# First full version of a two-layer graph kernel: hand-synchronised five-engine program with score pass, bit-packed adjacency and decayed-neighbour pass

A Trainium2 kernel in raw Bass, reviewed for correctness before it was run.

## The reference

~~~python
import numpy as np
import jax
import jax.numpy as jnp
def _softmax(x, axis=-1):
    return jax.nn.softmax(x, axis=axis)
def _gelu(x):
    return jax.nn.gelu(x, approximate=True)
def _silu(x):
    return jax.nn.silu(x)
def _sigmoid(x):
    return jax.nn.sigmoid(x)
def _layernorm(x, axis=-1, eps=1e-05):
    m = jnp.mean(x, axis=axis, keepdims=True)
    v = jnp.var(x, axis=axis, keepdims=True)
    return (x - m) / jnp.sqrt(v + eps)
def _scatter_add(tgt, idx, src, axis=0):
    return tgt.at[idx].add(src)
def _segment_sum(src, seg, n):
    return jax.ops.segment_sum(src, seg, n)
kernel_name = 'mk_adj_resnorm_d2_adj_r2_983db1'
def setup_inputs(seed: int=0):
    np.random.seed(seed)
    _w = jnp.asarray
    def _rec_inputs():
        import jax
        import jax.numpy as jnp
        _gk = jax.random.key(seed)
        x = -9.806e-05 + 1 * jax.random.normal(jax.random.fold_in(_gk, 1), (4096, 64), jnp.float32)
        _a = jax.random.bernoulli(jax.random.fold_in(_gk, 2), 0.000488281, (4096, 4096))
        _af = _a.astype(jnp.float32)
        adj = _af
        return (x, adj)
    x, adj = _rec_inputs()
    def _L0_gnn_setup():
        import jax, jax.numpy as jnp
        import numpy as np
        N = 4096
        D = 64
        key = jax.random.key(seed)
        ks = jax.random.split(key, 13)
        s = 0.05
        return {'object_features': jax.random.normal(ks[0], (N, D), dtype=jnp.float32), 'relationship_features': jax.random.normal(ks[1], (N, D), dtype=jnp.float32), 'adjacency_matrix': (jax.random.uniform(ks[2], (N, N)) < 0.05).astype(jnp.float32), 'W_obj': jax.random.normal(ks[3], (D, D), dtype=jnp.float32) * s, 'b_obj': jax.random.normal(ks[4], (D,), dtype=jnp.float32) * s, 'W_nobj': jax.random.normal(ks[5], (D, D), dtype=jnp.float32) * s, 'b_nobj': jax.random.normal(ks[6], (D,), dtype=jnp.float32) * s, 'W_rel': jax.random.normal(ks[7], (D, D), dtype=jnp.float32) * s, 'b_rel': jax.random.normal(ks[8], (D,), dtype=jnp.float32) * s, 'W_skip': jax.random.normal(ks[9], (D, D), dtype=jnp.float32) * s, 'b_skip': jax.random.normal(ks[10], (D,), dtype=jnp.float32) * s, 'Wa_w': jax.random.normal(ks[11], (2 * D, 1), dtype=jnp.float32) * s, 'Wa_b': jax.random.normal(ks[12], (1,), dtype=jnp.float32) * s}
    _L0_gnn_all = _L0_gnn_setup()
    _L0_gnn_in = {k: v for k, v in _L0_gnn_all.items() if k in ('relationship_features', 'W_obj', 'b_obj', 'W_nobj', 'b_nobj', 'W_rel', 'b_rel', 'W_skip', 'b_skip', 'Wa_w', 'Wa_b')}
    del _L0_gnn_all
    def _L1_gnn_setup():
        import jax, jax.numpy as jnp
        import numpy as np
        N, D_IN, D_OUT = (4096, 64, 64)
        MAX_NEIGH = 100
        DECAY = 0.5
        key = jax.random.key(seed)
        k1, k2, k3, k4 = jax.random.split(key, 4)
        stdv = 1.0 / np.sqrt(D_OUT)
        inputs = {'input': jax.random.normal(k1, (N, D_IN), dtype=jnp.float32), 'adj': jax.random.randint(k2, (N, N), 0, 2).astype(jnp.float32), 'weight': jax.random.uniform(k3, (D_IN, D_OUT), minval=-stdv, maxval=stdv, dtype=jnp.float32), 'bias': jax.random.uniform(k4, (D_OUT,), minval=-stdv, maxval=stdv, dtype=jnp.float32)}
        return inputs
    _L1_gnn_all = _L1_gnn_setup()
    _L1_gnn_in = {k: v for k, v in _L1_gnn_all.items() if k in ('weight', 'bias')}
    del _L1_gnn_all
    return {'x': x, 'adj': adj, 'L0_gnn_relationship_features': _L0_gnn_in['relationship_features'], 'L0_gnn_W_obj': _L0_gnn_in['W_obj'], 'L0_gnn_b_obj': _L0_gnn_in['b_obj'], 'L0_gnn_W_nobj': _L0_gnn_in['W_nobj'], 'L0_gnn_b_nobj': _L0_gnn_in['b_nobj'], 'L0_gnn_W_rel': _L0_gnn_in['W_rel'], 'L0_gnn_b_rel': _L0_gnn_in['b_rel'], 'L0_gnn_W_skip': _L0_gnn_in['W_skip'], 'L0_gnn_b_skip': _L0_gnn_in['b_skip'], 'L0_gnn_Wa_w': _L0_gnn_in['Wa_w'], 'L0_gnn_Wa_b': _L0_gnn_in['Wa_b'], 'L1_gnn_weight': _L1_gnn_in['weight'], 'L1_gnn_bias': _L1_gnn_in['bias']}
def reference(x, adj, L0_gnn_relationship_features, L0_gnn_W_obj, L0_gnn_b_obj, L0_gnn_W_nobj, L0_gnn_b_nobj, L0_gnn_W_rel, L0_gnn_b_rel, L0_gnn_W_skip, L0_gnn_b_skip, L0_gnn_Wa_w, L0_gnn_Wa_b, L1_gnn_weight, L1_gnn_bias):
    import jax
    import jax.numpy as jnp
    def _L0_gnn_ref(object_features, relationship_features, adjacency_matrix, W_obj, b_obj, W_nobj, b_nobj, W_rel, b_rel, W_skip, b_skip, Wa_w, Wa_b):
        import jax, jax.numpy as jnp
        import numpy as np
        N = 4096
        D = 64
        x, r, A = (object_features, relationship_features, adjacency_matrix)
        d = x.shape[1]
        msgs_obj = x @ W_obj + b_obj
        msgs_nbr = A.T @ (x @ W_nobj + b_nobj)
        msgs_rel = r @ W_rel + b_rel
        aggregated = msgs_obj + msgs_nbr + msgs_rel
        sx = x @ Wa_w[:d]
        sr = r @ Wa_w[d:]
        scores = (sx + sr.T + Wa_b) * A
        attention = jax.nn.softmax(scores, axis=1)
        attn_agg = jnp.einsum('ij,ik->ik', attention, aggregated)
        return x @ W_skip + b_skip + attn_agg
    def _L1_gnn_ref(input, adj, weight, bias):
        import jax, jax.numpy as jnp
        import numpy as np
        N, D_IN, D_OUT = (4096, 64, 64)
        MAX_NEIGH = 100
        DECAY = 0.5
        support = input @ weight
        mask = (adj != 0).astype(support.dtype)
        rank = jnp.cumsum(mask, axis=1)
        deg = rank[:, -1:]
        k = jnp.minimum(deg, float(MAX_NEIGH))
        pos = rank - (deg - k)
        w = mask * jnp.where(pos > 0, DECAY ** (k - pos), 0.0)
        out = w @ support + bias
        return out
    x = _layernorm(x + _L0_gnn_ref(x, L0_gnn_relationship_features, adj, L0_gnn_W_obj, L0_gnn_b_obj, L0_gnn_W_nobj, L0_gnn_b_nobj, L0_gnn_W_rel, L0_gnn_b_rel, L0_gnn_W_skip, L0_gnn_b_skip, L0_gnn_Wa_w, L0_gnn_Wa_b), axis=-1)
    x = _layernorm(x + _L1_gnn_ref(x, adj, L1_gnn_weight, L1_gnn_bias), axis=-1)
    return x
_drawn_inputs = setup_inputs
def setup_inputs(seed=0):
    import zlib
    import numpy as np
    out = dict(_drawn_inputs(seed))
    spreads = {}
    factors = {}
    for name, (base, spread) in spreads.items():
        noise = np.random.default_rng([zlib.crc32(name.encode()), seed]).standard_normal(out[name].shape)
        drawn = base * np.exp(spread * noise) if base else spread * noise
        out[name] = jnp.asarray(drawn.astype(out[name].dtype))
    for name, factor in factors.items():
        out[name] = (out[name] * factor).astype(out[name].dtype)
    return out
~~~

## The kernel

A first version; none has passed the check yet.

The kernel reads the 4096×4096 adjacency once. From it, it forms the softmax row sums, accumulates A.T @ (x W_nobj + b) in four PSUM banks, and packs four row tiles of A into bits of a u16 buffer. The second layer unpacks those bits and turns a running count from the right edge into a power-of-two weight through the bf16 bit pattern. It then multiplies by support split into hi/mid/lo bf16 parts. Rolled loops on each engine are joined by monotonic semaphores, with double-buffered `zb` and `tb` banks and four score slots.

~~~python
from contextlib import ExitStack
import concourse.bass as bass
from concourse import mybir
from concourse.alu_op_type import AluOpType as ALU
N, D, P = 4096, 64, 128
TILES = N // P
GT = 4
GROUPS = TILES // GT
QB = 8
UNITS = TILES // QB
QC = QB * P
ZC = 512
GW = GT * P
PAIRS = GROUPS // 2
PT = 2 * GT
MAX_NEIGH = 100
EPS = 1e-5
STEP = 128.0
OWN = 16384.0
SHIFT = 2.0 ** (127 - MAX_NEIGH)
ON = 2.0
WCOLS = 2 * D + 2
def build(nc, x, adj, rel, W_obj, b_obj, W_nobj, b_nobj, W_rel, b_rel, W_skip, b_skip, Wa_w, Wa_b,
          W_l1, b_l1, out):
    fp32, bf16, u16 = mybir.dt.float32, mybir.dt.bfloat16, mybir.dt.uint16
    ACT = mybir.ActivationFunctionType
    AX = mybir.AxisListType.X
    es = ExitStack()
    with es:
        def sb(name, shape, dt):
            return es.enter_context(nc.sbuf_tensor(name, shape, dt))
        def sem(name):
            return es.enter_context(nc.semaphore(name))
        packed = sb("packed", [P, GROUPS, TILES, P], u16)
        area_a = sb("area_a", [P, UNITS, GT, QC], fp32)
        stage = area_a[:, :, :, :].rearrange("p u t c -> p (u t c)").bitcast(u16).rearrange(
            "p (a b t c) -> p a b t c", a=2, b=TILES, t=GT)
        stage_bf = area_a[:, :, :, :].rearrange("p u t c -> p (u t c)").bitcast(bf16).rearrange(
            "p (a b i) -> p a b i", a=2, b=TILES)
        area_p = sb("area_p", [P, GT * QC], fp32)
        scores = area_p[:, :].rearrange("p (t c) -> p t c", t=GT)
        xr = area_p[:, :].rearrange("p (t c) -> p t c", t=TILES)
        x1 = area_p[:, 0:TILES * D].rearrange("p (t d) -> p t d", t=TILES)
        x1b = area_p[:, TILES * D:2 * TILES * D].rearrange("p (t d) -> p t d", t=TILES)
        area_y = sb("area_y", [P, TILES, D], fp32)
        base = sb("base", [P, TILES, D], fp32)
        parts = sb("parts", [P, TILES, 3 * D], bf16)
        area_z = sb("area_z", [P, 2, N], bf16)
        z_cols, z_rows = area_z[:, 0, :], area_z[:, 1, :]
        weights = area_z[:, 0, 0:2 * 2 * GW].bitcast(u16).rearrange("p (a s i) -> p a s i", a=2, s=2)
        weights_bf = area_z[:, 0, 0:2 * 2 * GW].rearrange("p (a s i) -> p a s i", a=2, s=2)
        x1t = area_z[0:D, 1, 0:2 * QC].bitcast(fp32)
        xrt = sb("xrt", [P, 2, GW], fp32)
        tmp_a = xrt[:, 0, :].rearrange("p (t d) -> p t d", t=QB)
        tmp_b = xrt[:, 1, :].rearrange("p (t d) -> p t d", t=QB)
        supp = sb("supp", [P, QB, D], fp32)
        rest = sb("rest", [P, QB, D], fp32)
        rest_y = sb("rest_y", [P, GT, D], fp32)
        identf = sb("identf", [P, P], fp32)
        ident = sb("ident", [P, GT, P], bf16)
        upto = sb("upto", [P, P], bf16)
        beyond = sb("beyond", [P, P], bf16)
        w_all = sb("w_all", [P, WCOLS], fp32)
        w_agg = sb("w_agg", [P, D], fp32)
        w_l1 = sb("w_l1", [D, D], fp32)
        bias = sb("bias", [P, 6, D], fp32)
        wab = sb("wab", [P, 1], fp32)
        floor = sb("floor", [P, 1], fp32)
        cs = sb("cs", [P, 2, TILES], fp32)
        cs_rest = sb("cs_rest", [P, 2, TILES], fp32)
        cs_parts = sb("cs_parts", [P, 2, TILES, 6], bf16)
        top = sb("top", [P, GT, 2], fp32)
        negmax = sb("negmax", [P, TILES, UNITS], fp32)
        sums = sb("sums", [P, TILES, UNITS], fp32)
        small = sb("small", [P, 8, TILES], fp32)
        share = sb("share", [P, TILES, UNITS], fp32)
        ln = sb("ln", [P, 8, QB], fp32)
        acc = [es.enter_context(nc.psum_tensor(f"acc{i}", [P, 512], fp32)) for i in range(4)]
        zb = [es.enter_context(nc.psum_tensor(f"zb{i}", [P, 512], fp32)) for i in range(2)]
        tb = [es.enter_context(nc.psum_tensor(f"tb{i}", [P, 512], fp32)) for i in range(2)]
        xr_loaded, w_loaded, zeroed = sem("xr_loaded"), sem("w_loaded"), sem("zeroed")
        consts = sem("consts")
        a_loaded = [sem(f"a_loaded{q}") for q in range(UNITS)]
        xrt_ready, xrt_saved, proj_ready, proj_saved = sem("xrt_ready"), sem("xrt_saved"), sem("proj_ready"), sem("proj_saved")
        skip_ready, cs_ready, zt_ready, zt_saved = sem("skip_ready"), sem("cs_ready"), sem("zt_ready"), sem("zt_saved")
        y_saved, y_split = sem("y_saved"), sem("y_split")
        z_ready, z_free = sem("z_ready"), sem("z_free")
        t_ready, t_free = sem("t_ready"), sem("t_free")
        unit_read = sem("unit_read")
        max_ready, p_free = sem("max_ready"), sem("p_free")
        share_in, share_out = sem("share_in"), sem("share_out")
        var_ready, std_ready = sem("var_ready"), sem("std_ready")
        x1_ready, x1t_ready, x1t_saved = sem("x1_ready"), sem("x1t_ready"), sem("x1t_saved")
        s_ready, s_saved, s_split = sem("s_ready"), sem("s_saved"), sem("s_split")
        x1b_ready = sem("x1b_ready")
        staged = sem("staged")
        v_ready, w_ready, w_used = sem("v_ready"), sem("w_ready"), sem("w_used")
        acc_free = sem("acc_free")
        out_ready, out_done = sem("out_ready"), sem("out_done")
        dve_done, pool_done = sem("dve_done"), sem("pool_done")
        adj_v = adj.rearrange("(g t p) c -> p g t c", t=GT, p=P)
        x_v = x.rearrange("(t p) d -> p t d", p=P)
        r_v = rel.rearrange("(t p) d -> p t d", p=P)
        out_v = out.rearrange("(t p) d -> p t d", p=P)
        def block_t(q, t, b):
            v = area_a[:, q, t, b * P:(b + 1) * P].bitcast(bf16)
            return v.rearrange("p (c h) -> p c h", h=2)[:, :, 1]
        block = es.enter_context(nc.Block())
        @block.sync
        def _(sp):
            sp.dma_start(xr[:, :, 0:D], x_v).then_inc(xr_loaded, 16)
            sp.dma_start(xr[:, :, D:2 * D], r_v).then_inc(xr_loaded, 16)
            for q in range(UNITS):
                sp.dma_start(area_a[:, q, :, :], adj_v[:, 0, :, q * QC:(q + 1) * QC]).then_inc(a_loaded[q], 16)
            with sp.Fori(1, GROUPS) as g:
                for q in range(UNITS):
                    sp.wait_ge(unit_read, g * UNITS + (q + 1 - UNITS))
                    sp.wait_ge(z_free, (g * UNITS + (q + 1 - UNITS)) * QB + 2)
                    sp.dma_start(area_a[:, q, :, :], adj_v[:, bass.ds(g, 1), :, q * QC:(q + 1) * QC].rearrange("p g t c -> p (g t) c")).then_inc(a_loaded[q], 16)
            with sp.Fori(0, PAIRS) as g:
                sp.wait_ge(out_ready, g + 1)
                sp.dma_start(out_v[:, bass.ds(g * PT, PT), :], x1b[:, bass.ds(g * PT, PT), :]).then_inc(out_done, 16)
            sp.wait_ge(out_done, 16 * PAIRS)
        @block.gpsimd
        def _(pool):
            count = [0]
            def link(ins):
                count[0] += 1
                ins.then_inc(pool_done, 1)
                pool.wait_ge(pool_done, count[0])
            nc.gpsimd.memset(w_all[:], 0.0).then_inc(zeroed, 1)
            nc.gpsimd.memset(identf[:], 0.0)
            for t in range(GT):
                nc.gpsimd.memset(ident[:, t, :], 0.0)
            nc.gpsimd.memset(floor[:], STEP * (MAX_NEIGH + 1) - OWN)
            nc.gpsimd.memset(upto[:], -STEP / ON)
            link(nc.gpsimd.memset(beyond[:], -STEP / ON))
            def diagonal(tile, fill):
                return nc.gpsimd.affine_select(out=tile, in_=tile, compare_op=ALU.not_equal, fill=fill, base=0,
                                               pattern=[[-1, P]], channel_multiplier=1)
            diagonal(identf[:, :], 1.0)
            for t in range(GT):
                diagonal(ident[:, t, :], 2.0 ** t)
            nc.gpsimd.affine_select(out=upto[:, :], in_=upto[:, :], compare_op=ALU.is_ge, fill=0.0, base=0,
                                    pattern=[[-1, P]], channel_multiplier=1)
            link(nc.gpsimd.affine_select(out=beyond[:, :], in_=beyond[:, :], compare_op=ALU.is_ge, fill=0.0, base=0,
                                         pattern=[[1, P]], channel_multiplier=-1))
            diagonal(upto[:, :], (OWN - STEP) / ON)
            diagonal(beyond[:, :], -OWN / ON).then_inc(consts, 1)
            nc.gpsimd.memset(area_z[:, :, :], 0.0).then_inc(zeroed, 1)
            pool.wait_ge(w_loaded, 16 * 13)
            pool.wait_ge(xr_loaded, 32)
            nc.gpsimd.tensor_tensor(bias[:, 5, :], bias[:, 2, :], bias[:, 3, :], ALU.add)
            nc.gpsimd.tensor_tensor(base[:, :, :], xr[:, :, 0:D], bias[:, 1:2, :].broadcast_to([P, TILES, D]), ALU.add).then_inc(skip_ready, 1)
            done = count[0]
            with pool.Fori(0, GROUPS) as g:
                y = area_y[:, bass.ds(g * GT, GT), :]
                hi, mid, lo = (parts[:, bass.ds(g * GT, GT), k * D:(k + 1) * D] for k in range(3))
                pool.wait_ge(y_saved, g + 1)
                nc.gpsimd.tensor_copy(hi, y).then_inc(pool_done, 1)
                pool.wait_ge(pool_done, g * 4 + (done + 1))
                nc.gpsimd.tensor_tensor(rest_y[:, :, :], y, hi, ALU.subtract).then_inc(pool_done, 1)
                pool.wait_ge(pool_done, g * 4 + (done + 2))
                nc.gpsimd.tensor_copy(mid, rest_y[:, :, :]).then_inc(pool_done, 1)
                pool.wait_ge(pool_done, g * 4 + (done + 3))
                nc.gpsimd.tensor_tensor(lo, rest_y[:, :, :], mid, ALU.subtract).then_inc(y_split, 1)
                pool.wait_ge(y_split, g + 1)
                nc.gpsimd.tensor_copy(rest_y[:, :, 0:1], rest_y[:, :, 0:1]).then_inc(pool_done, 1)
            for n, m in enumerate(reversed(range(4))):
                pool.wait_ge(x1_ready, n + 1)
                rows = slice(m * QB, (m + 1) * QB)
                nc.gpsimd.tensor_tensor(x1b[:, rows, :], x1[:, rows, :], bias[:, 4:5, :].broadcast_to([P, QB, D]), ALU.add).then_inc(x1b_ready, 1)
        @block.scalar
        def _(act):
            act.dma_start(bias[:, 0, :], b_nobj.partition_broadcast(P)).then_inc(w_loaded, 16)
            act.dma_start(bias[:, 1, :], b_skip.partition_broadcast(P)).then_inc(w_loaded, 16)
            act.dma_start(bias[:, 2, :], b_obj.partition_broadcast(P)).then_inc(w_loaded, 16)
            act.dma_start(bias[:, 3, :], b_rel.partition_broadcast(P)).then_inc(w_loaded, 16)
            act.dma_start(bias[:, 4, :], b_l1.partition_broadcast(P)).then_inc(w_loaded, 16)
            act.dma_start(wab[:, :], Wa_b.partition_broadcast(P)).then_inc(w_loaded, 16)
            act.dma_start(w_agg[0:D, :], W_obj).then_inc(w_loaded, 16)
            act.dma_start(w_agg[D:P, :], W_rel).then_inc(w_loaded, 16)
            act.dma_start(w_l1[:, :], W_l1).then_inc(w_loaded, 16)
            act.wait_ge(zeroed, 1)
            act.dma_start(w_all[0:D, 0:D], W_nobj).then_inc(w_loaded, 16)
            act.dma_start(w_all[0:D, D:2 * D], W_skip).then_inc(w_loaded, 16)
            act.dma_start(w_all[0:D, 2 * D:2 * D + 1], Wa_w[0:D, :]).then_inc(w_loaded, 16)
            act.dma_start(w_all[D:P, 2 * D + 1:2 * D + 2], Wa_w[D:2 * D, :]).then_inc(w_loaded, 16)
            for k in range(GROUPS):
                act.wait_ge(xrt_ready, k + 1)
                if k >= 2:
                    act.wait_ge(proj_ready, k - 1)
                nc.scalar.activation(xrt[:, k % 2, :], tb[k % 2][:, :], ACT.Copy).then_inc(xrt_saved, 1)
            act.wait_ge(zeroed, 2)
            for k in range(4):
                act.wait_ge(zt_ready, 2 * k + 1)
                nc.scalar.activation(z_cols[0:6, k * QC:(k + 1) * QC], tb[0][:, :].bitcast(bf16)[0:6, :], ACT.Copy).then_inc(zt_saved, 1)
            with act.Fori(0, GROUPS) as g:
                for q in range(UNITS):
                    for t in range(GT):
                        act.wait_ge(max_ready, g * (UNITS * GT) + (q * GT + t + 1))
                        nc.scalar.activation(scores[:, t, :], scores[:, t, :], ACT.Exp,
                                             bias=negmax[:, bass.ds(g * GT + t, 1), q],
                                             accum_out=sums[:, bass.ds(g * GT + t, 1), q]).then_inc(p_free, 1)
                        if t % 2:
                            s = t // 2
                            act.wait_ge(t_ready, g * (2 * UNITS) + (2 * q + s + 1))
                            nc.scalar.activation(
                                packed[:, bass.ds(g, 1), q * QB + s * 4:q * QB + s * 4 + 4, :].rearrange("p g b i -> p (g b i)"),
                                tb[s][:, :], ACT.Copy).then_inc(t_free, 1)
            act.wait_ge(share_in, 1)
            nc.scalar.activation(share[:, :, :], share[:, :, :], ACT.Exp).then_inc(share_out, 1)
            def std(n):
                act.wait_ge(var_ready, n + 1)
                nc.scalar.activation(ln[:, 2, :], ln[:, 1, :], ACT.Sqrt).then_inc(std_ready, 1)
            def save_x1t(n):
                for s in range(2):
                    act.wait_ge(x1t_ready, 2 * n + s + 1)
                    if s == 0 and n:
                        act.wait_ge(s_ready, n)
                    nc.scalar.activation(x1t[:, s * 512:(s + 1) * 512], tb[s][0:D, :], ACT.Copy).then_inc(x1t_saved, 1)
            def save_support(n, m):
                act.wait_ge(s_ready, n + 1)
                if n:
                    act.wait_ge(s_split, n)
                nc.scalar.activation(supp[:, :, :].rearrange("p t d -> p (t d)"), tb[0][:, :], ACT.Copy, scale=SHIFT).then_inc(s_saved, 1)
                act.wait_ge(s_saved, 2 * n + 1)
                nc.scalar.activation(parts[:, m * QB:(m + 1) * QB, 0:D], supp[:, :, :], ACT.Copy).then_inc(s_saved, 1)
            def weigh(p, b, a, first):
                n = 2 * (TILES - 1 - b) + a
                act.wait_ge(v_ready, p * (2 * TILES) + (n + 1))
                if not (first and n < 4):
                    act.wait_ge(w_used, p * (2 * TILES) + (n - 3))
                nc.scalar.activation(weights[:, a, b % 2, :], zb[a][:, :], ACT.Relu, bias=floor[:, 0:1]).then_inc(w_ready, 1)
            std(0)
            save_x1t(0)
            save_support(0, 3)
            for b in reversed(range(TILES)):
                for a in range(2):
                    weigh(0, b, a, True)
                if b >= QB:
                    n = 4 - b // QB
                    if b % QB == 7:
                        std(n)
                    if b % QB == 5:
                        save_x1t(n)
                    if b % QB == 4:
                        save_support(n, 3 - n)
            with act.Fori(1, PAIRS) as p:
                for b in reversed(range(TILES)):
                    for a in range(2):
                        weigh(p, b, a, False)
                    if b == TILES - 4:
                        act.wait_ge(var_ready, p + 4)
                        nc.scalar.activation(ln[:, 2, :], ln[:, 1, :], ACT.Sqrt).then_inc(std_ready, 1)
            std(4 + PAIRS - 1)
        @block.vector
        def _(dve):
            count = [0]
            def link(ins):
                count[0] += 1
                ins.then_inc(dve_done, 1)
                dve.wait_ge(dve_done, count[0])
            dve.wait_ge(skip_ready, 1)
            for k in range(GROUPS):
                dve.wait_ge(proj_ready, k + 1)
                for h in range(2):
                    rows = slice(k * GT + 2 * h, k * GT + 2 * h + 2)
                    z = zb[h][:, 0:2 * WCOLS].rearrange("p (t c) -> p t c", t=2)
                    y = nc.vector.tensor_tensor(area_y[:, rows, :], z[:, :, 0:D], bias[:, 0:1, :].broadcast_to([P, 2, D]), ALU.add)
                    if h:
                        y.then_inc(y_saved, 1)
                    nc.vector.tensor_tensor(base[:, rows, :], z[:, :, D:2 * D], base[:, rows, :], ALU.add)
                    nc.vector.tensor_copy(cs[:, 0, rows], z[:, :, 2 * D + 1])
                    last = nc.vector.tensor_scalar(cs[:, 1, rows], z[:, :, 2 * D], wab[:, 0:1], None, ALU.add)
                last.then_inc(proj_saved, 1)
            dve.wait_ge(proj_saved, GROUPS)
            nc.vector.memset(cs_parts[:, 0, :, 3:6], 1.0)
            nc.vector.memset(cs_parts[:, 1, :, 0:3], 1.0)
            hi = [cs_parts[:, 0, :, 0], cs_parts[:, 1, :, 3]]
            mid = [cs_parts[:, 0, :, 1], cs_parts[:, 1, :, 4]]
            lo = [cs_parts[:, 0, :, 2], cs_parts[:, 1, :, 5]]
            for k in range(2):
                link(nc.vector.tensor_copy(hi[k], cs[:, k, :]))
                link(nc.vector.tensor_tensor(cs_rest[:, k, :], cs[:, k, :], hi[k], ALU.subtract))
                link(nc.vector.tensor_copy(mid[k], cs_rest[:, k, :]))
                last = nc.vector.tensor_tensor(lo[k], cs_rest[:, k, :], mid[k], ALU.subtract)
            last.then_inc(cs_ready, 1)
            dve.wait_ge(zeroed, 2)
            for k in range(4):
                dve.wait_ge(zt_ready, 2 * k + 2)
                last = nc.vector.tensor_copy(z_rows[0:6, k * QC:(k + 1) * QC], tb[1][:, :].bitcast(bf16)[0:6, :])
                last.then_inc(zt_saved, 1)
            with dve.Fori(0, GROUPS) as g:
                for q in range(UNITS):
                    dve.wait_ge(a_loaded[q], g * 16 + 16)
                    first = g * (UNITS * QB) + q * QB
                    def neg_max(t):
                        dve.wait_ge(z_free, first + (2 * t + 4))
                        nc.vector.tensor_scalar(negmax[:, bass.ds(g * GT + t, 1), q], top[:, t, 0:1], top[:, t, 1:2], -1.0,
                                                ALU.max, ALU.mult).then_inc(max_ready, 1)
                    for t in range(GT):
                        dve.wait_ge(p_free, g * (UNITS * GT) + (q * GT + t + 1))
                        for h in range(2):
                            dve.wait_ge(z_ready, first + (2 * t + h + 1))
                            cols = slice(h * ZC, (h + 1) * ZC)
                            nc.vector.tensor_tensor_reduce(out=scores[:, t, cols], in0=area_a[:, q, t, cols], in1=zb[h][:, :],
                                                           scale=1.0, scalar=-3.0e38, op0=ALU.mult, op1=ALU.max,
                                                           accum_out=top[:, t, h:h + 1]).then_inc(z_free, 1)
                        if t:
                            neg_max(t - 1)
                    neg_max(GT - 1)
            dve.wait_ge(unit_read, GROUPS * UNITS)
            dve.wait_ge(y_split, GROUPS)
            for m in reversed(range(4)):
                nc.vector.tensor_tensor(area_y[:, m * QB:(m + 1) * QB, :], acc[m][:, :].rearrange("p (t d) -> p t d", t=QB),
                                        bias[:, 5:6, :].broadcast_to([P, QB, D]), ALU.add).then_inc(acc_free, 1)
            def unpack(p, c, first):
                if not first:
                    dve.wait_ge(v_ready, p * (2 * TILES) + (2 * (1 - c * QB) if c else 0))
                for a in range(2):
                    src = packed[:, bass.ds(p * 2 + a, 1), c * QB:(c + 1) * QB, :].rearrange("p g b i -> p (g b) i")
                    for t in range(GT):
                        last = nc.vector.tensor_scalar(stage[:, a, c * QB:(c + 1) * QB, t, :], src, 1 << t, 14 - t,
                                                       ALU.bitwise_and, ALU.logical_shift_left)
                last.then_inc(staged, 1)
            dve.wait_ge(p_free, GROUPS * UNITS * GT + GT)
            dve.wait_ge(max_ready, GROUPS * UNITS * GT)
            low, total, inverse, rho = (small[:, k, :] for k in range(4))
            link(nc.vector.tensor_reduce(low, negmax[:, :, :], AX, ALU.min))
            nc.vector.tensor_tensor(share[:, :, :], low.unsqueeze(2).broadcast_to([P, TILES, UNITS]), negmax[:, :, :],
                                    ALU.subtract).then_inc(share_in, 1)
            dve.wait_ge(t_free, GROUPS * UNITS * 2 + 2)
            unpack(0, 3, True)
            dve.wait_ge(share_out, 1)
            link(nc.vector.tensor_tensor(share[:, :, :], share[:, :, :], sums[:, :, :], ALU.mult))
            link(nc.vector.tensor_reduce(total, share[:, :, :], AX, ALU.add))
            link(nc.vector.reciprocal(inverse, total))
            link(nc.vector.tensor_tensor(share[:, :, :], share[:, :, :], inverse.unsqueeze(2).broadcast_to([P, TILES, UNITS]), ALU.mult))
            link(nc.vector.tensor_reduce(rho, share[:, :, :], AX, ALU.add))
            mean, var, s0, inv, s1 = ln[:, 0, :], ln[:, 1, :], ln[:, 2, :], ln[:, 3, :], ln[:, 4, :]
            def wide(v):
                return v.unsqueeze(2).broadcast_to([P, QB, D])
            def norm_a(step, y):
                step(nc.vector.tensor_reduce(mean, y, AX, ALU.add))
                step(nc.vector.tensor_scalar(mean, mean, 1.0 / D, None, ALU.mult))
                step(nc.vector.tensor_tensor(y, y, wide(mean), ALU.subtract))
                step(nc.vector.tensor_tensor(tmp_b, y, y, ALU.mult))
                step(nc.vector.tensor_reduce(var, tmp_b, AX, ALU.add))
                nc.vector.tensor_scalar(var, var, 1.0 / D, EPS, ALU.mult, ALU.add).then_inc(var_ready, 1)
            def norm_b(step, y, dst):
                step(nc.vector.reciprocal(inv, s0))
                step(nc.vector.tensor_tensor(s1, var, inv, ALU.mult))
                step(nc.vector.tensor_tensor(s1, s1, s0, ALU.add))
                step(nc.vector.reciprocal(inv, s1))
                step(nc.vector.tensor_scalar(inv, inv, 2.0, None, ALU.mult))
                return nc.vector.tensor_tensor(dst, y, wide(inv), ALU.mult)
            def batch(n):
                m = 3 - n
                rows = slice(m * QB, (m + 1) * QB)
                link(nc.vector.tensor_tensor(tmp_a, area_y[:, rows, :], wide(small[:, 3, rows]), ALU.mult))
                link(nc.vector.tensor_tensor(tmp_a, tmp_a, base[:, rows, :], ALU.add))
                norm_a(link, tmp_a)
                dve.wait_ge(std_ready, n + 1)
                norm_b(link, tmp_a, x1[:, rows, :]).then_inc(x1_ready, 1)
            def split_support(n):
                m = 3 - n
                hi, mid, lo = (parts[:, m * QB:(m + 1) * QB, k * D:(k + 1) * D] for k in range(3))
                dve.wait_ge(s_saved, 2 * n + 2)
                link(nc.vector.tensor_tensor(rest[:, :, :], supp[:, :, :], hi, ALU.subtract))
                link(nc.vector.tensor_copy(mid, rest[:, :, :]))
                nc.vector.tensor_tensor(lo, rest[:, :, :], mid, ALU.subtract).then_inc(s_split, 1)
            dve.wait_ge(acc_free, 4)
            batch(0)
            split_support(0)
            for n in range(1, 4):
                unpack(0, 3 - n, True)
                batch(n)
                split_support(n)
            def take(p, step):
                for a in range(2):
                    dve.wait_ge(w_used, p * (2 * TILES) + (2 * TILES - 1 + a))
                    for h in range(2):
                        nc.vector.tensor_reduce(tmp_a[:, 4 * a + 2 * h:4 * a + 2 * h + 2, :],
                                                acc[2 * a + h][:, 0:6 * D].rearrange("p (t k d) -> p t d k", t=2, k=3),
                                                AX, ALU.add).then_inc(acc_free, 1)
            def finish_a(p, step):
                rows = bass.ds(p * PT, PT) if not isinstance(p, int) else slice(p * PT, (p + 1) * PT)
                dve.wait_ge(acc_free, p * 4 + 8)
                step(nc.vector.tensor_tensor(tmp_a, tmp_a, x1b[:, rows, :], ALU.add))
                norm_a(step, tmp_a)
            def finish_b(p, step):
                rows = bass.ds(p * PT, PT) if not isinstance(p, int) else slice(p * PT, (p + 1) * PT)
                dve.wait_ge(std_ready, p + 5)
                norm_b(step, tmp_a, x1b[:, rows, :]).then_inc(out_ready, 1)
            dve.wait_ge(x1b_ready, 4)
            before = count[0]
            with dve.Fori(1, PAIRS) as p:
                here = [0]
                def step(ins):
                    here[0] += 1
                    ins.then_inc(dve_done, 1)
                    dve.wait_ge(dve_done, p * 11 + (before - 11 + here[0]))
                for c in (3, 2, 1):
                    unpack(p, c, False)
                take(p - 1, step)
                finish_a(p - 1, step)
                unpack(p, 0, False)
                finish_b(p - 1, step)
                assert here[0] == 11
            count[0] += 11 * (PAIRS - 1)
            take(PAIRS - 1, link)
            finish_a(PAIRS - 1, link)
            finish_b(PAIRS - 1, link)
        @block.tensor
        def _(pe):
            mm = nc.tensor.matmul
            pe.wait_ge(consts, 1)
            pe.wait_ge(xr_loaded, 32)
            def transpose_xr(k):
                if k >= 2:
                    pe.wait_ge(xrt_saved, k - 1)
                for j in range(GT):
                    last = nc.tensor.transpose(tb[k % 2][:, j * P:(j + 1) * P], xr[:, k * GT + j, :], identf[:, :])
                last.then_inc(xrt_ready, 1)
            transpose_xr(0)
            pe.wait_ge(w_loaded, 16 * 13)
            for k in range(GROUPS):
                if k + 1 < GROUPS:
                    transpose_xr(k + 1)
                pe.wait_ge(xrt_saved, k + 1)
                if k:
                    pe.wait_ge(proj_saved, k)
                for j in range(GT):
                    t = k * GT + j
                    lhs = xrt[:, k % 2, j * P:(j + 1) * P]
                    mm(zb[j // 2][:, (j % 2) * WCOLS:(j % 2 + 1) * WCOLS], lhs, w_all[:, :], start=j % 2 == 0, stop=True, skip_group_check=True)
                    last = mm(acc[t // QB][:, (t % QB) * D:(t % QB + 1) * D], lhs, w_agg[:, :], start=t % QB == 0, stop=True, skip_group_check=True)
                last.then_inc(proj_ready, 1)
            pe.wait_ge(cs_ready, 1)
            for k in range(4):
                if k:
                    pe.wait_ge(zt_saved, 2 * k)
                for i in range(2):
                    for j in range(QB):
                        last = nc.tensor.transpose(tb[i][:, :].bitcast(bf16)[0:6, j * P:(j + 1) * P], cs_parts[:, i, k * QB + j, :], ident[:, 0, :])
                    last.then_inc(zt_ready, 1)
            pe.wait_ge(zt_saved, 8)
            pe.wait_ge(proj_saved, GROUPS)
            with pe.Fori(0, GROUPS) as g:
                pe.wait_ge(y_split, g + 1)
                for q in range(UNITS):
                    pe.wait_ge(a_loaded[q], g * 16 + 16)
                    for b in range(QB):
                        t, h = b // 2, b % 2
                        pe.wait_ge(z_free, g * (UNITS * QB) + (q * QB + b + 1))
                        mm(zb[h][:, :], z_rows[:, bass.ds(g * GW + t * P, P)], z_cols[:, q * QC + h * ZC:q * QC + (h + 1) * ZC],
                           start=True, stop=True).then_inc(z_ready, 1)
                        s = b // 4
                        if b % 4 == 0:
                            pe.wait_ge(t_free, g * (2 * UNITS) + (2 * q + s + 1))
                        for t in range(GT):
                            lhs = block_t(q, t, b)
                            last = mm(tb[s][:, (b % 4) * P:(b % 4 + 1) * P], lhs, ident[:, t, :],
                                      start=b % 4 == 0 and t == 0, stop=True, skip_group_check=True)
                            if b % 4 == 3 and t == GT - 1:
                                last.then_inc(t_ready, 1)
                            for k in range(3):
                                last = mm(acc[q][:, b * D:(b + 1) * D], lhs,
                                          parts[:, bass.ds(g * GT + t, 1), k * D:(k + 1) * D].rearrange("p g d -> p (g d)"),
                                          start=False, stop=True, skip_group_check=True)
                    last.then_inc(unit_read, 1)
            def transpose_x1(n):
                m = 3 - n
                pe.wait_ge(x1_ready, n + 1)
                if n:
                    pe.wait_ge(s_saved, 2 * n)
                else:
                    pe.wait_ge(t_free, GROUPS * UNITS * 2 + 2)
                for s in range(2):
                    for j in range(4):
                        last = nc.tensor.transpose(tb[s][0:D, j * P:(j + 1) * P], x1[:, m * QB + s * 4 + j, :], identf[:, :])
                    last.then_inc(x1t_ready, 1)
            def support(n):
                pe.wait_ge(x1t_saved, 2 * n + 2)
                for j in range(QB):
                    last = mm(tb[0][:, j * D:(j + 1) * D], x1t[:, j * P:(j + 1) * P], w_l1[:, :], start=j == 0, stop=True, skip_group_check=True)
                last.then_inc(s_ready, 1)
            def count_in(b, a):
                mm(zb[a][:, :], upto[:, :], stage_bf[:, a, b, :], start=b == TILES - 1, stop=True, skip_group_check=True).then_inc(v_ready, 1)
            def pair(p, first):
                pe.wait_ge(staged, p * 4 + 1)
                for a in range(2):
                    count_in(TILES - 1, a)
                for b in reversed(range(TILES)):
                    if b % QB == 7 and first:
                        pe.wait_ge(s_split, 4 - b // QB)
                    for a in range(2):
                        n = 2 * (TILES - 1 - b) + a
                        pe.wait_ge(w_ready, p * (2 * TILES) + (n + 1))
                        if b:
                            last = mm(zb[a][:, :], beyond[:, :], stage_bf[:, a, b, :], start=False, stop=True, skip_group_check=True)
                            if b % QB == 0 and not a:
                                pe.wait_ge(staged, p * 4 + (4 - b // QB + 1))
                            count_in(b - 1, a)
                        if b == TILES - 1:
                            pe.wait_ge(acc_free, p * 4 + (2 * a + 2) if not first else 4)
                        for t in range(GT):
                            last = mm(acc[2 * a + t // 2][:, (t % 2) * 3 * D:(t % 2 + 1) * 3 * D],
                                      weights_bf[:, a, b % 2, t * P:(t + 1) * P], parts[:, b, :],
                                      start=b == TILES - 1 and t % 2 == 0, stop=True, skip_group_check=True)
                        last.then_inc(w_used, 1)
                    if first and b >= QB:
                        n = 4 - b // QB
                        if b % QB == 6:
                            transpose_x1(n)
                        if b % QB == 5:
                            support(n)
            pe.wait_ge(unit_read, GROUPS * UNITS)
            transpose_x1(0)
            support(0)
            pair(0, True)
            with pe.Fori(1, PAIRS) as p:
                pair(p, False)
_ORDER = ["x", "adj", "L0_gnn_relationship_features", "L0_gnn_W_obj", "L0_gnn_b_obj", "L0_gnn_W_nobj", "L0_gnn_b_nobj",
          "L0_gnn_W_rel", "L0_gnn_b_rel", "L0_gnn_W_skip", "L0_gnn_b_skip", "L0_gnn_Wa_w", "L0_gnn_Wa_b",
          "L1_gnn_weight", "L1_gnn_bias"]
def kernel(**inputs):
    import numpy as np
    import concourse.bacc as bacc
    from concourse.bass_utils import run_bass_kernel_spmd
    nc = bacc.Bacc("TRN2", target_bir_lowering=False, num_devices=1)
    arrays, args = {}, []
    for name in _ORDER:
        a = np.ascontiguousarray(inputs[name])
        arrays[f"in_{name}"] = a
        args.append(nc.dram_tensor(f"in_{name}", a.shape, mybir.dt.from_np(a.dtype), kind="ExternalInput").ap())
    out = nc.dram_tensor("out", (N, D), mybir.dt.float32, kind="ExternalOutput").ap()
    build(nc, *args, out)
    r = run_bass_kernel_spmd(nc, [arrays], core_ids=[0])
    return r.results[0]["out"]
~~~

## The check

The check is the build for the chip, then a run in the instruction-level simulator with its race detector on. The run must end, and the outputs must be finite and agree with the reference within bounds. The ways it can end:

A. it passes
B. a data race: two accesses to the same memory (SBUF, PSUM or DRAM) that nothing orders, a PSUM bank conflict among them
C. a semaphore race: a wait that different increments can meet, or an increment or clear that is not ordered with a wait and can change what the wait sees
D. deadlock or hang: instructions wait on each other for ever, whether the build finds the cycle, the simulator stops, or the run times out
E. NaN or inf turns up in an output or on the way
F. wrong values: finite, but they differ from the reference by more than the check allows
G. a read of memory that was never written or still holds another tile's data, or an access out of bounds
H. the build refuses the kernel: no space, an operand or instruction that the hardware rules do not allow, or a check of the builder such as low-precision accumulation
I. the chip stops the program with an error

## The review, before the run

**Score-loop semaphores (highest risk).** Three semaphores hand buffers back to their writer: `z_free` (two `zb` banks), `t_free` (two `tb` banks) and `p_free` (four score rows). The wait values assume starting credits of 2, 2 and 4.

- `neg_max(t)` waits `first + (2 * t + 4)`, although only `first + 2t + 2` reductions have been issued by then.
- SP waits `(...)*QB + 2` on `z_free`.
- DVE later waits `p_free` for `GROUPS * UNITS * GT + GT` = 132, and `t_free` for `GROUPS * UNITS * 2 + 2` = 66.

The increments are as follows.

- `z_free` is raised only by `tensor_tensor_reduce(...).then_inc(z_free, 1)`, 256 times.
- `p_free` is raised only by the Exp, 128 times.
- `t_free` is raised only by the packed Copy, 64 times.

Nothing in the projection, `cs_parts` or `zt` code raises any of the three. `nc.semaphore(name)` is given no initial value, and every other semaphore here counts from 0. So 132 and 66 can never be reached.

The stall comes on the first trip, g=0, q=0.

- PE, b=0: `pe.wait_ge(z_free, ... b + 1)` needs 1 and the value is 0. No score matmul is issued.
- DVE, t=0: `dve.wait_ge(p_free, ... t + 1)` needs 1 and the value is 0. No reduction is issued, so there is no `z_free` and no `max_ready`.
- ACT, t=0: waits `max_ready` ≥ 1, so there is no Exp and no `p_free`.
- SP, g=1: waits `unit_read` ≥ 1, which PE never gives.
- Pool finishes its eight y-splits, then waits on `x1_ready`.

This is a closed cycle. The entry waits `zt_saved` 8 and `proj_saved` 8 make the banks safe to take, but they supply no credit.

**Does anything fail before that point?**

- Loads: 13 DMAs raise `w_loaded` to 208, and every wait asks for `16 * 13`. `xr_loaded` is waited for at 32. The `w_all` DMAs follow `zeroed` ≥ 1.
- `tb`/`xrt` rotation: transpose k waits `xrt_saved` ≥ k-1, and ACT waits `proj_ready` ≥ k-1 before rewriting `xrt[k%2]`. Safe.
- `zb` in the projections: PE waits `proj_saved` ≥ k before group k. The second 130 columns use start=False after a start that cleared the whole bank, which is the first-matmul-only idiom on the Trainium skill's PSUM page. Safe.
- `base`: Pool writes it, `skip_ready` releases it, and DVE then updates it. Safe.
- Y split: `pool_done` advances four per trip from `done` = 2, and the `rest_y` reuse is covered. Safe.
- `cs_parts`: all six columns of both halves are written, the dependent steps are linked, and PE waits `cs_ready`. Safe.
- `zt`: ACT and DVE each raise `zt_saved` once per k, and neither can run ahead, because PE issues k+1 only at 2k+2. Safe.
- `area_z`: memset to zero before rows 0–5 are written, guarded by `zeroed` ≥ 2, so the 128-deep contraction reads no unwritten memory.

**Space.** SBUF sums to about 210.5 kB per partition, against roughly 208 KiB (212,992 bytes) usable. That is tight but fits. PSUM uses exactly eight banks.

**Build.** The least certain expressions merge a size-1 dynamic dimension, such as `.rearrange("p g d -> p (g d)")` on `parts`. They should pass if unit dimensions are dropped.

**Later phases.** `acc_free` has real increments: 4, then 4 per pair against `p*4 + (2a+2)`. `w_used` waits `n - 3` with the first four skipped. `var_ready` is p+4 in the loop. Bit 14 in bf16 is 2.0, matching `ON`. None of this is reached.

The place that deserves the least trust is the first trip of the score loops, where `z_free`, `p_free` and `t_free` are spent before anyone has earned them.

Chances: A 2%, B 2%, C 1%, D 89%, E 0.5%, F 0.5%, G 1%, H 3.5%, I 0.5%.

Forecast: D

## The result

The version deadlocked.

~~~text
DeadlockException: Deadlock detected!
simulate(): machine quiescent with 9 timeline(s) still parked — deadlock:
  core 0 I-236: parked on SemWait { wait: SyncWait { sync_type: semaphore, id: 129, ant_name: Some("x1_ready"), wait_mode: sem_ge_imm, wait_value: Some(1), wait_reg: None }, receive_overhead_ns: 35 }
  core 0 I-238: parked on DeviceAcquire { device: Engine { engine: Pool, component: WAIT_STAGE }, role: OTHER, parts: DeviceParts { mask: 65535, mode: 0 } }
  core 0 I-240: parked on DeviceAcquire { device: Engine { engine: Pool, component: WAIT_STAGE }, role: OTHER, parts: DeviceParts { mask: 65535, mode: 0 } }
  core 0 I-242: parked on DeviceAcquire { device: Engine { engine: Pool, component: WAIT_STAGE }, role: OTHER, parts: DeviceParts { mask: 65535, mode: 0 } }
  core 0 I-4109: parked on DeviceAcquire { device: Engine { engine: Pool, component: WAIT_STAGE }, role: OTHER, parts: DeviceParts { mask: 65535, mode: 0 } }
  core 0 I-4125: parked on SemWait { wait: SyncWait { sync_type: semaphore, id: 122, ant_name: Some("unit_read"), wait_mode: sem_ge_reg, wait_value: None, wait_reg: Some("SP_tmp_65") }, receive_overhead_ns: 0 }
  core 0 I-4140: parked on SemWait { wait: SyncWait { sync_type: semaphore, id: 123, ant_name: Some("max_ready"), wait_mode: sem_ge_reg, wait_value: None, wait_reg: Some("Activation_tmp_297") }, receive_overhead_ns: 4 }
  core 0 I-4167: parked on SemWait { wait: SyncWait { sync_type: semaphore, id: 124, ant_name: Some("p_free"), wait_mode: sem_ge_reg, wait_value: None, wait_reg: Some("DVE_tmp_1269") }, receive_overhead_ns: 11 }
  core 0 I-4200: parked on SemWait { wait: SyncWait { sync_type: semaphore, id: 119, ant_name: Some("z_free"), wait_mode: sem_ge_reg, wait_value: None, wait_reg: Some("PE_tmp_2199") }, receive_overhead_ns: 12 }
  Core 0: DVE waits for ACT, ACT waits for DVE.
  The program has branches, so an instruction said to be still to come may never run.
  Core 0: DVE is stuck at I-4167 (FusedRegOps, just before kernel.py:307): p_free (Sem124) is 0 and must be >= 1. ACT I-310 (Activation, kernel.py:202) would add 1, but comes 1 instruction after I-4140, where ACT is stuck; 15 more instructions would add to it.
  Core 0: ACT is stuck at I-4140 (FusedRegOps, just before kernel.py:202): max_ready (Sem123) is 0 and must be >= 1. DVE I-1302 (TensorScalarPtr, kernel.py:300) would add 1, but comes 14 instructions after I-4167, where DVE is stuck; 15 more instructions would add to it.
[cut]
~~~

## The repair

A later version passed the same check. Against the failing version:

~~~diff
--- before.py
+++ after.py
@@ -98,6 +98,7 @@
         acc_free = sem("acc_free")
         out_ready, out_done = sem("out_ready"), sem("out_done")
         dve_done, pool_done = sem("dve_done"), sem("pool_done")
+        passed, passed_pool = sem("passed"), sem("passed_pool")
         adj_v = adj.rearrange("(g t p) c -> p g t c", t=GT, p=P)
         x_v = x.rearrange("(t p) d -> p t d", p=P)
         r_v = rel.rearrange("(t p) d -> p t d", p=P)
@@ -157,14 +158,19 @@
                 y = area_y[:, bass.ds(g * GT, GT), :]
                 hi, mid, lo = (parts[:, bass.ds(g * GT, GT), k * D:(k + 1) * D] for k in range(3))
                 pool.wait_ge(y_saved, g + 1)
+                pool.sem_inc(passed_pool, 1)
                 nc.gpsimd.tensor_copy(hi, y).then_inc(pool_done, 1)
                 pool.wait_ge(pool_done, g * 4 + (done + 1))
+                pool.sem_inc(passed_pool, 1)
                 nc.gpsimd.tensor_tensor(rest_y[:, :, :], y, hi, ALU.subtract).then_inc(pool_done, 1)
                 pool.wait_ge(pool_done, g * 4 + (done + 2))
+                pool.sem_inc(passed_pool, 1)
                 nc.gpsimd.tensor_copy(mid, rest_y[:, :, :]).then_inc(pool_done, 1)
                 pool.wait_ge(pool_done, g * 4 + (done + 3))
+                pool.sem_inc(passed_pool, 1)
                 nc.gpsimd.tensor_tensor(lo, rest_y[:, :, :], mid, ALU.subtract).then_inc(y_split, 1)
                 pool.wait_ge(y_split, g + 1)
+                pool.sem_inc(passed_pool, 1)
                 nc.gpsimd.tensor_copy(rest_y[:, :, 0:1], rest_y[:, :, 0:1]).then_inc(pool_done, 1)
             for n, m in enumerate(reversed(range(4))):
                 pool.wait_ge(x1_ready, n + 1)
@@ -195,6 +201,9 @@
             for k in range(4):
                 act.wait_ge(zt_ready, 2 * k + 1)
                 nc.scalar.activation(z_cols[0:6, k * QC:(k + 1) * QC], tb[0][:, :].bitcast(bf16)[0:6, :], ACT.Copy).then_inc(zt_saved, 1)
+            act.wait_ge(zt_saved, 8)
+            act.sem_inc(t_free, 2)
+            act.sem_inc(p_free, GT)
             with act.Fori(0, GROUPS) as g:
                 for q in range(UNITS):
                     for t in range(GT):
@@ -275,6 +284,7 @@
                     last = nc.vector.tensor_scalar(cs[:, 1, rows], z[:, :, 2 * D], wab[:, 0:1], None, ALU.add)
                 last.then_inc(proj_saved, 1)
             dve.wait_ge(proj_saved, GROUPS)
+            dve.sem_inc(z_free, 2)
             nc.vector.memset(cs_parts[:, 0, :, 3:6], 1.0)
             nc.vector.memset(cs_parts[:, 1, :, 0:3], 1.0)
             hi = [cs_parts[:, 0, :, 0], cs_parts[:, 1, :, 3]]
@@ -304,6 +314,7 @@
                         for h in range(2):
                             dve.wait_ge(z_ready, first + (2 * t + h + 1))
                             cols = slice(h * ZC, (h + 1) * ZC)
+                            dve.sem_inc(passed, 1)
                             nc.vector.tensor_tensor_reduce(out=scores[:, t, cols], in0=area_a[:, q, t, cols], in1=zb[h][:, :],
                                                            scale=1.0, scalar=-3.0e38, op0=ALU.mult, op1=ALU.max,
                                                            accum_out=top[:, t, h:h + 1]).then_inc(z_free, 1)
@@ -378,6 +389,7 @@
                 batch(n)
                 split_support(n)
             def take(p, step):
+                dve.wait_ge(out_ready, p)
                 for a in range(2):
                     dve.wait_ge(w_used, p * (2 * TILES) + (2 * TILES - 1 + a))
                     for h in range(2):
@@ -394,6 +406,7 @@
                 dve.wait_ge(std_ready, p + 5)
                 norm_b(step, tmp_a, x1b[:, rows, :]).then_inc(out_ready, 1)
             dve.wait_ge(x1b_ready, 4)
+            dve.wait_ge(x1_ready, 4)
             before = count[0]
             with dve.Fori(1, PAIRS) as p:
                 here = [0]
~~~

## Which parts matter

Each of these was run through the same check:

- the repair without its part at lines 160 to 168 (from `nc.gpsimd.tensor_copy(hi, y).then_inc(pool_done, 1)`) of the failing version: passed the check
- the repair without its part at lines 307 to 307 (from `nc.vector.tensor_tensor_reduce(out=scores[:, t, cols], in0=area_a[:, q`) of the failing version: passed the check
- the repair without its part at lines 381 to 397 (from `for a in range(2):`) of the failing version: failed with a data race ("RaceCondition: Single-core race (core 0) / WRITE(xrt) without proper synchronization with prior op READ(xrt) which is DVE instruction #878, but this WRITE is only synchronized with DVE instructions through #877. / Prior Instruction I-1998 : DVE TensorTensor wait:S[dve_done]>=R[DVE_tmp_1995] out=[dt.float32@area_p_set:R[DVE_tmp_1930][[4096, 128], [1, 512]]] in=[dt.float32@xrt_set:[[1024, 128], [1, 512]], dt.float32@ln_set+24:[[64, 128], [1, 8], [0, 64]]] op=AluOpType.mult  update:S[out_ready]++1")
- only the part of the repair at lines 101 to 101 (from `adj_v = adj.rearrange("(g t p) c -> p g t c", t=GT, p=P)`) of the failing version: deadlocked, as before
- only the part of the repair at lines 198 to 198 (from `with act.Fori(0, GROUPS) as g:`) of the failing version: deadlocked, as before
- only the part of the repair at lines 278 to 278 (from `nc.vector.memset(cs_parts[:, 0, :, 3:6], 1.0)`) of the failing version: deadlocked, as before

## Why

**Fault.** The score pass hands three buffers back through semaphores whose wait values count a starting credit that no line deposits.

- PE waits `pe.wait_ge(z_free, g * (UNITS * QB) + (q * QB + b + 1))` before each `zb` matmul. The only increments are on `tensor_tensor_reduce`.
- DVE waits `dve.wait_ge(p_free, g * (UNITS * GT) + (q * GT + t + 1))` before writing a score row. The only increments are on the Exp.
- PE waits on `t_free` before refilling `tb`. The only increments are on the `packed` Copy.

At g=0, q=0 the first wait on each is for 1 and the count is 0. Later waits show the intended credits:

- `neg_max` asks for `first + (2 * t + 4)` when the reductions through row t number `first + 2t + 2`, so 2.
- `p_free` is waited for at 132 against 128 Exps, so 4.
- `t_free` is waited for at 66 against 64 Copies, so 2.

**Order of events.** On DVE, the `p_free` wait (I-4167) comes first and `neg_max` (I-1302), which raises `max_ready`, 14 instructions later. On ACT, the `max_ready` wait (I-4140) comes first and the Exp (I-310), which raises `p_free`, one instruction later. So DVE waits for ACT and ACT for DVE, as the tool says. The threshold of 1 for `p_free` is reached only with g, q and t all 0, so this is the first row of the first trip.

PE is in a second cycle. Its `z_free` wait (I-4200) stands before the matmul that raises `z_ready`. DVE's reduction, which would raise `z_free`, stands behind both the `p_free` wait and a `z_ready` wait. SP on `unit_read` and Pool on `x1_ready` are stopped downstream.

**Repair.** The deadlock is removed by `dve.sem_inc(z_free, 2)` together with `act.sem_inc(t_free, 2)` and `act.sem_inc(p_free, GT)`. The run with only the DVE part and the run with only the ACT part both deadlocked, so neither suffices alone. By the code, `z_free` alone leaves DVE on `p_free`, and the ACT part alone leaves PE on `z_free`.

This is a cure, because each credit is given after its buffer is free. `z_free` follows `dve.wait_ge(proj_saved, GROUPS)`, when `zb` has been read. The other two follow `act.wait_ge(zt_saved, 8)`, when both `tb` banks have been copied out. By then the readers of `xr`, which shares memory with `scores`, are done as well: PE's transposes and Pool's `base` add.

**A second fault, hidden behind the first.** Without `dve.wait_ge(out_ready, p)` and `dve.wait_ge(x1_ready, 4)`, the repaired kernel fails with a race on `xrt`. `tmp_a` is a view of `xrt`. The last operation of `norm_b` reads `tmp_a` and raises `out_ready`, while the next `take` writes `tmp_a` without waiting for it. The message lists `out_ready` as the update of the prior instruction, which is what the first added wait covers.

**Unrelated lines.** The increments of `passed_pool` and of `passed` can each be left out and the check still passes. No wait on either appears in the repair. Declaring the two semaphores alone leaves the deadlock.

**Not settled.** No run separates the `out_ready` wait from the `x1_ready` wait. The first may suffice, since Pool already waits on `x1_ready` before raising `x1b_ready`. No run separates `t_free` from `p_free`. What the `passed` counters were for is not shown.

## On a chip

The same program would hang on a chip if these semaphores start at 0 there, as in the simulator, because no instruction outside the cycle raises them. The Trainium skill's page on debugging hangs lists an unsatisfiable set of semaphore waits as a usual cause of a kernel hang. The chip itself was not run.

## The review in hindsight

The forecast was right, and so was the mechanism. The deciding step was to list every increment of `z_free`, `p_free` and `t_free`, and then note: "Nothing in the projection, `cs_parts` or `zt` code raises any of the three." Setting 132 against 128 and 66 against 64 showed that the credits were assumed. The trace of the first trip placed PE on `z_free`, DVE on `p_free`, ACT on `max_ready`, SP on `unit_read` and Pool on `x1_ready`. All five appear in the tool's output.

One detail is inexact: `neg_max(t)` for t below 3 is called after the reductions of row t + 1, so `first + 2t + 4` have been issued by then, and the count of `first + 2t + 2` at the call holds only for the last row. The conclusion stands, since that last call waits for two more than have been issued.

There is also one real gap. The "Later phases" paragraph counted semaphores but did not follow `tmp_a`, and the only `xrt` item covered the projection rotation. The code shows the open reuse: `norm_b` ends in `tensor_tensor(dst, y, wide(inv), ALU.mult)` on `tmp_a` with only `out_ready` raised. The next `take` writes `tmp_a` after waits that do not include `out_ready`. The run of the repair without the added waits fails there. This does not affect the forecast, because the deadlock comes first.

## What to carry to other kernels

In a hand-synchronised pipeline, total the increments of every buffer-return semaphore and compare them with the largest wait value. A difference equal to the number of buffers suggests that the code counts on a starting credit, so find the line that deposits it and the wait that makes it safe. Then trace the first trip of each engine with every semaphore at 0. After a deadlock is found, keep reading past it: here a scratch tile rewritten on the same engine, with no wait on its last reader, was a data race behind the deadlock.
